# A change to a kernel

A Trainium2 kernel in raw Bass. Each change is traced through the code before it is run; then its result is given, and at the end why.

## The inputs

From the reference program:

~~~python
kernel_name = 'mk_cond_resid_d4_seqx_r2_3bbf1d'
~~~

The reference program's inputs, by name, type and shape:

~~~text
x: float32 [128, 128, 2048]
cond_128: float32 [128, 128]
fside_S_0: float32 [128]
L0_cond_weight: float32 [128, 32, 9]
L0_cond_c_weight: float32 [128, 128]
L1_cond_W0: float32 [128, 128]
L1_cond_b0: float32 [128]
L1_cond_W1: float32 [128, 128]
L1_cond_b1: float32 [128]
L1_cond_W2: float32 [128, 8]
L1_cond_b2: float32 [8]
L1_cond_weight: float32 [8, 128, 128, 1]
L1_cond_bias_k: float32 [8, 128]
L2_cond_weight: float32 [128, 32, 9]
L2_cond_c_weight: float32 [128, 128]
L3_cond_W0: float32 [128, 128]
L3_cond_b0: float32 [128]
L3_cond_W1: float32 [128, 128]
L3_cond_b1: float32 [128]
L3_cond_W2: float32 [128, 8]
L3_cond_b2: float32 [8]
L3_cond_weight: float32 [8, 128, 128, 1]
L3_cond_bias_k: float32 [8, 128]
~~~

## The kernel

This version passes the check below. Parts that the changes do not touch are left out, as marked.

~~~python
from contextlib import ExitStack
import concourse.bass as bass
from concourse import mybir
F32 = mybir.dt.float32
ALU = mybir.AluOpType
ACT = mybir.ActivationFunctionType
AX = mybir.AxisListType
P = 128
GROUPS = 4
CG = P // GROUPS
PH = 4
PAR = 2
BLOCK = PH * PAR
BANK = 512
PB = 2
PRODUCTS = 4
SPREAD = 4
WARMING = 8
EYE_ROW = 1
ONLY_EVEN, BOTH, SIGNED, ONLY_ODD = range(PRODUCTS)
PROD_ORDER = (BOTH, SIGNED, ONLY_EVEN, ONLY_ODD)
A, B_HALF = 0, 1
LOWER, UPPER = slice(0, P // 2), slice(P // 2, P)
LEADING, TRAILING = (0, 1), (2, 3)
CONV_SIGNALS = 8
COPIES = 3
def conditioned_layers(nc, x, wide, bias_k, b2, experts, expert_rows, conv_w, out):
    B, C, L = x.shape
    PAIRS = B // PB
    EXPERTS = bias_k.shape[0]
    R = L // BLOCK
    ROW = R + 1
    XROW = L + BLOCK
    T = PB * ROW
    HALF = PH * T + 1
    SLICE = P * P // PH
    SETS = SLICE // BANK
    LEAD = 2
    assert C == P and B == P and PB * R == BANK and PAR * R == BANK and PAIRS > 4
    mix_dram = [nc.dram_tensor(f"mix_dram{m}", (B, P * P), F32).ap() for m in range(2)]
    with ExitStack() as ctx:
        def sb(name, shape, dtype=F32):
            return ctx.enter_context(nc.sbuf_tensor(name, shape, dtype))
        def sem(name):
            return ctx.enter_context(nc.semaphore(name))
# ... lines 46 to 49 left out
        shared = [sb(f"shared{v}", [P, 2, GROUPS, BANK]) for v in range(2)]
# ... lines 51 to 53 left out
        prod_w = [sb(f"prod_w{v}", [P, PRODUCTS, PH, P]) for v in range(2)]
        bias_table = sb("bias_table", [P, B + 2 * LEAD * PB, 2])
# ... lines 56 to 60 left out
        hid = [{"h": sb(f"h{m}", [P, P]), "h1": sb(f"h1_{m}", [P, P]), "nmax": sb(f"nmax{m}", [P, 1]),
                "exp": sb(f"exp{m}", [P, EXPERTS]), "sum": sb(f"den{m}", [P, 1]), "inv": sb(f"inv{m}", [P, 1]),
                "att": sb(f"att{m}", [P, EXPERTS, SPREAD]), "att_t": sb(f"att_t{m}", [P, B]),
                "beta": sb(f"beta{m}", [P, B])} for m in range(2)]
        psum = ctx.enter_context(nc.psum_tensor("psum", [P, 2, 4, BANK], F32))
# ... lines 66 to 69 left out
        weighted = [early[:, 2 + m].rearrange("p (k o) -> p k o", k=EXPERTS) for m in range(2)]
        centre_taps = [mixw[v][:].rearrange("p b g o -> p (b g o)")[:, 0:BANK].rearrange("p (s c) -> p s c", s=PH)
                       for v in range(2)]
# ... lines 73 to 75 left out
                 outb[:, 0, :], outb[:, 1, :]]
        homes = [h if len(h.shape) == 3 else h.rearrange("p (r c) -> p r c", r=PH) for h in homes]
        AHEAD = 14
        home_of = list(range(10)) + [0, 1, 4, 5, 10, 11]
        LAST_IN_SHARED, LAST_IN_Y, LAST_IN_DIFF = ((6, 7), (10, 11)), ((2, 3), (12, 13)), (8, 9)
        ATT_BANK = ((A, 0), (A, 1))
        wide_at = [0]
        def field(cols):
            wide_at[0] += cols
            return wide_sb[:, wide_at[0] - cols:wide_at[0]]
        emb_sb, eye_sb, small_eye, fside_sb = field(B), field(P), field(CG), field(1)
# ... lines 87 to 91 left out
        small_loaded = sem("small_loaded")
        taps_loaded = [sem(f"taps_loaded{v}") for v in range(2)]
        taps_step = sem("taps_step")
        taps_ready = sem("taps_ready")
        x2_clear = sem("x2_clear")
        edges_clear = sem("edges_clear")
        rows_loaded = [sem(f"rows_loaded{m}") for m in range(2)]
# ... lines 99 to 108 left out
        ctx_pe = sem("ctx_pe")
        beta_ready = sem("beta_ready")
        through_pe = sem("through_pe")
        blended = sem("blended")
        bias_pe = sem("bias_pe")
        bias_ready = sem("bias_ready")
        agg_pe = sem("agg_pe")
        agg_taken = {"act": sem("agg_taken_act"), "dve": sem("agg_taken_dve")}
        agg_stored = [sem(f"agg_stored{j}") for j in range(2 * SETS)]
        picked = sem("picked")
        x_loaded = sem("x_loaded")
        diff_ready = [sem(f"diff_ready{v}") for v in range(2)]
        conv_done = [sem(f"conv_done{v}") for v in range(2)]
        shared_ready = [sem(f"shared_ready{v}") for v in range(2)]
        sums_taken = [sem(f"sums_taken{v}") for v in range(2)]
        y_ready = [sem(f"y_ready{v}") for v in range(2)]
# ... lines 125 to 127 left out
        x2_upper = sem("x2_upper")
        out_upper = sem("out_upper")
        agg_part = sem("agg_part")
        sums_part = sem("sums_part")
        y_part = sem("y_part")
        out_ready = sem("out_ready")
        out_stored = [sem(f"out_stored{b}") for b in range(PB)]
        SMALL_LOADS = 16 * 2
        MIX_LOADS = 16 * PH
        def half_of(j):
            return A if j == 1 else j % 2
        HALVED = (2, 3, 4, 5, 6)
        def taken(j):
            return agg_taken["act"], j + 1
        def upper_taken(j):
            return agg_taken["dve"], HALVED.index(j) + 1
        def same_home_before(j):
            return max(k for k in range(j) if home_of[k] == home_of[j])
        def load_x_on(queue, n):
            for b in range(PB):
                queue.dma_start(xin[:, b * XROW + PH:b * XROW + PH + L], x[PB * n + b]).then_inc(x_loaded, 16)
        def load_mix_on(queue, m, n, home=None):
            home = m if home is None else home
            src = mix_dram[m].rearrange("b (g i o) -> i b g o", g=GROUPS, i=CG)
            for r in range(PH):
                queue.dma_start(mixw[home][CG * r:CG * (r + 1)], src[:, bass.ds(PB * n, PB)]
                                ).then_inc(mix_loaded[home], 16)
        def whole(i):
            return isinstance(i, int)
        def pipeline(eng, step):
            step(0)
            step(1)
            with nc.Fori(2, PAIRS - 2, engines=[eng.engine], hint_back_edge=True) as i:
                step(i)
            for i in range(PAIRS - 2, PAIRS + 2):
                step(i)
        def has_front(i):
            return not (whole(i) and i >= PAIRS)
        def has_middle(i):
            return not (whole(i) and not 1 <= i <= PAIRS)
        def has_back(i):
            return not (whole(i) and i < 2)
        def has_next(i):
            return not (whole(i) and i + 1 >= PAIRS)
        def diff_of(v, kind):
            if v == 0:
                return diff0[:, PROD_ORDER.index(kind)]
            return {BOTH: diff2[:, 0], SIGNED: diff2[:, 1], ONLY_EVEN: diff0[:, 0], ONLY_ODD: diff0[:, 1]}[kind]
        def x2_of(b, phases):
            into = x2[:].rearrange("p (j c) -> p j c", j=PAR)[:, :, 0:PH * T]
            into = into.rearrange("p j (r b m) -> p j r b m", r=PH, b=PB)[:, :, phases, b, 0:R]
            return into, psum[:, b, :, :].rearrange("p r (j m) -> p j r m", j=PAR)[:, :, phases]
        def out_of(b, phases):
            return (outb[:, b, :].rearrange("p (m j r) -> p m j r", j=PAR, r=PH)[:, :, :, phases],
                    psum[:, b, :, :].rearrange("p r (j m) -> p m j r", j=PAR)[:, :, :, phases])
        block = ctx.enter_context(nc.Block())
        @block.sync
        def _(sp):
            def load_taps(v):
                for d, into in enumerate((prod_w[v][:, ONLY_EVEN], centre_taps[v], prod_w[v][:, ONLY_ODD])):
                    sp.dma_start(into, conv_w[v][:, d]).then_inc(taps_loaded[v], 16)
            def load_rows(m):
                sp.wait_ge(rows_clear[m], 1)
                for at, given in ((slice(0, P, SPREAD), slice(0, P // SPREAD)),
                                  (slice(EYE_ROW, P, CG), slice(P // SPREAD, P // SPREAD + PH))):
                    into = rows[m][at, :].rearrange("q (n c) -> q n c", n=SETS)
                    sp.dma_start(into, expert_rows[m][:, given].rearrange("n q c -> q n c")
                                 ).then_inc(rows_loaded[m], 16)
            def columns_of(m, j):
                return mix_dram[m].rearrange("b (r c) -> b r c", r=PH)[:, :, j * BANK:(j + 1) * BANK]
# ... lines 198 to 201 left out
            load_rows(1)
            def store_agg(j):
                m, part = divmod(j, SETS)
                sp.wait_ge(*taken(j))
                if j in HALVED:
                    sp.wait_ge(*upper_taken(j))
                if j == AHEAD:
                    sp.wait_ge(agg_part, 1)
                sp.dma_start(columns_of(m, part), homes[home_of[j]]).then_inc(agg_stored[j], 16)
            for j in range(SETS):
                store_agg(j)
            load_taps(1)
            sp.wait_ge(taps_ready, 1)
            for j in range(SETS):
                sp.wait_ge(agg_stored[j], 16)
            load_mix_on(sp, 0, 0)
            sp.wait_ge(diff_ready[0], PRODUCTS)
            load_x_on(sp, 1)
            for j in range(SETS, AHEAD):
                store_agg(j)
            def step(i):
# ... lines 223 to 225 left out
                if whole(i) and i == 1:
                    for j in range(SETS, 2 * SETS):
                        sp.wait_ge(agg_stored[j], 16)
                    sp.wait_ge(taps_ready, 2)
                    load_mix_on(sp, 1, 0)
                if whole(i) and i == PAIRS:
                    sp.wait_ge(mix_done[0], PB * PAIRS)
# ... lines 233 to 255 left out
        def _(pool):
            pool.memset(rows[1], 0.0).then_inc(rows_clear[1], 1)
            for b in range(PB):
                pool.memset(xin[:, b * XROW:b * XROW + PH], 0.0)
                e = pool.memset(xin[:, b * XROW + PH + L:(b + 1) * XROW], 0.0)
            e.then_inc(edges_clear, 1)
            pool.memset(x2[:], 0.0).then_inc(x2_clear, 1)
            pool.wait_ge(par_loaded, 16)
            step = [0]
            def done(ins):
                step[0] += 1
                ins.then_inc(taps_step, 1)
                pool.wait_ge(taps_step, step[0])
            for v in range(2):
                middle = centre_taps[v]
                w = prod_w[v]
                pool.wait_ge(taps_loaded[v], 16 * 3)
                if v == 1:
                    pool.wait_ge(diff_ready[0], PRODUCTS)
                for s in range(PH):
                    centre = middle[:, s, CG * s:CG * (s + 1)]
                    pool.tensor_tensor(centre, centre, small_eye, ALU.add)
                done(pool.tensor_tensor(w[:, SIGNED], w[:, ONLY_EVEN], w[:, ONLY_ODD], ALU.add))
                pool.tensor_scalar(middle, middle, 0.5, None, ALU.mult)
                done(pool.tensor_scalar(w[:, SIGNED], w[:, SIGNED], 0.5, None, ALU.mult))
                done(pool.tensor_tensor(w[:, BOTH], w[:, SIGNED], middle, ALU.add))
                pool.tensor_tensor(w[:, SIGNED], middle, w[:, SIGNED], ALU.subtract).then_inc(taps_ready, 1)
        @block.tensor
        def _(pe):
            pe.wait_ge(blank, 1)
# ... lines 286 to 303 left out
            def bias_through_experts(m):
                pe.wait_ge(experts_loaded[m], 16)
                for n in range(2):
                    mm = pe.matmul(psum[:, B_HALF, 2 * m + n, :], hid[m]["beta"][:],
                                   expert_sb[m][:, PH * n:PH * (n + 1), :], start=True, stop=True)
                mm.then_inc(through_pe, 1)
# ... lines 310 to 315 left out
                                   hid[m]["att"][:].rearrange("b k f -> b (k f)"), eye_sb,
                                   start=True, stop=True)
                mm.then_inc(mlp_pe, 1)
            def finish_bias(m):
                pe.wait_ge(blended, m + 1)
                into = psum[:, B_HALF, 2 * m, 0:B]
                pe.matmul(into, hid[m]["h"][:], eye_sb, start=True, stop=False)
                pe.matmul(into, eye_sb, hid[m]["beta"][:], start=False, stop=False)
                pe.matmul(into, bias_k_sb[:, m, :], hid[m]["att_t"][0:CG, :], start=False, stop=True
                          ).then_inc(bias_pe, 1)
            def aggregate(m, j, half):
                for r in range(PH):
                    mm = pe.matmul(psum[:, half, r, :], hid[m]["att_t"][CG * r:CG * (r + 1), :],
                                   rows[m][CG * r:CG * (r + 1), j * BANK:(j + 1) * BANK],
                                   start=True, stop=True)
                mm.then_inc(agg_pe, 1)
            pe.wait_ge(att_t_ready, 2)
            pe.wait_ge(rows_loaded[0], 16 * 2)
            aggregate(0, 0, half_of(0))
            bias_through_experts(1)
            pe.wait_ge(*taken(0))
            aggregate(0, 1, half_of(1))
            finish_bias(0)
            finish_bias(1)
            pe.wait_ge(*taken(1))
            aggregate(0, 2, half_of(2))
            pe.wait_ge(bias_ready, 2)
            aggregate(0, 3, half_of(3))
            for j in range(4, AHEAD):
                if j == SETS:
                    pe.wait_ge(rows_loaded[1], 16 * 2)
                pe.wait_ge(*taken(j - 2))
                if j - 2 in HALVED:
                    pe.wait_ge(*upper_taken(j - 2))
                aggregate(j // SETS, j % SETS, half_of(j))
            def nothing():
                pass
            def conv_tile(v, kind, half, s, g, cols, start=False, stop=False):
                at = slice(CG * g, CG * (g + 1))
                moving = diff_of(v, kind).rearrange("p (s b m) -> p s b m", s=PH, b=PB)[at, s, :, 0:R]
                return pe.matmul(psum[cols, half, g, :], prod_w[v][at, kind, s, cols], moving,
                                 start=start, stop=stop, skip_group_check=True)
            def wide_set(v, kind, half, s, groups, start=False, stop=False):
                for g in groups:
                    for cols in (LOWER, UPPER):
                        mm = conv_tile(v, kind, half, s, g, cols, start, stop)
                return mm
            def divided_set(v, s, groups, halves):
                for g in groups:
                    mm = conv_tile(v, ONLY_EVEN, halves[0], s, g, LOWER, stop=s == 1)
                    other = conv_tile(v, ONLY_ODD, halves[1], s + 2, g, UPPER)
                return mm
            def conv(v, n, a_free, b_free, diffs, late, halves=(A, B_HALF), second=nothing, odd=None):
                A, B_HALF = halves
                sem_a, count_a = a_free
                pe.wait_ge(taps_ready, v + 1)
                pe.wait_ge(diff_ready[v], diffs[0])
                pe.wait_ge(sem_a, count_a)
                wide_set(v, BOTH, A, 0, LEADING, start=True)
                late()
                wide_set(v, BOTH, A, 1, LEADING)
                wide_set(v, BOTH, A, 0, TRAILING, start=True)
                second()
                wide_set(v, BOTH, A, 2, LEADING)
                wide_set(v, BOTH, A, 1, TRAILING)
                wide_set(v, BOTH, A, 3, LEADING).then_inc(conv_done[v], 1)
                wide_set(v, BOTH, A, 2, TRAILING)
                sem_b, count_b = b_free
                pe.wait_ge(diff_ready[v], diffs[1])
                pe.wait_ge(sem_b, count_b)
                wide_set(v, SIGNED, B_HALF, 0, LEADING, start=True)
                wide_set(v, BOTH, A, 3, TRAILING).then_inc(conv_done[v], 1)
                for s in range(1, PH):
                    mm = wide_set(v, SIGNED, B_HALF, s, LEADING)
                    if s == PH - 1:
                        mm.then_inc(conv_done[v], 1)
                    wide_set(v, SIGNED, B_HALF, s - 1, TRAILING, start=s == 1)
                pe.wait_ge(diff_ready[v], diffs[2])
                pe.wait_ge(shared_ready[v], COPIES * n + 1)
                wide_set(v, ONLY_EVEN, A, 3, LEADING)
                wide_set(v, SIGNED, B_HALF, 3, TRAILING).then_inc(conv_done[v], 1)
                wide_set(v, ONLY_EVEN, A, 2, LEADING)
                wide_set(v, ONLY_EVEN, A, 3, TRAILING)
                pe.wait_ge(shared_ready[v], COPIES * n + 2)
                if odd is not None:
                    pe.wait_ge(diff_ready[v], odd)
                divided_set(v, 0, LEADING, halves)
                wide_set(v, ONLY_EVEN, A, 2, TRAILING)
                divided_set(v, 1, LEADING, halves).then_inc(conv_done[v], 1)
                pe.wait_ge(shared_ready[v], COPIES * n + 3)
                divided_set(v, 0, TRAILING, halves)
                wide_set(v, ONLY_ODD, B_HALF, 0, LEADING)
                divided_set(v, 1, TRAILING, halves).then_inc(conv_done[v], 1)
                wide_set(v, ONLY_ODD, B_HALF, 1, LEADING, stop=True).then_inc(conv_done[v], 1)
                wide_set(v, ONLY_ODD, B_HALF, 0, TRAILING)
            def conv_tail(v, half=B_HALF):
                wide_set(v, ONLY_ODD, half, 1, TRAILING, stop=True).then_inc(conv_done[v], 1)
            def mix_set(m, half, b, g, rows_at, home=None):
                home = m if home is None else home
                for r in rows_at:
                    at = slice(CG * r, CG * (r + 1))
                    for cols in (LOWER, UPPER):
                        mm = pe.matmul(psum[cols, half, r, :], mixw[home][at, b, g, cols], y[home][at, :, g, b, :],
                                       start=g == 0, stop=g == GROUPS - 1)
                return mm
            def mix(m, n, a_free, a_free_trailing, b_free, late, parts=False):
                if parts:
                    pe.wait_ge(y_part, 2)
                else:
                    pe.wait_ge(y_ready[m], 2 * n + 2)
                pe.wait_ge(mix_loaded[m], MIX_LOADS * (n + 1))
                pe.wait_ge(*a_free)
                mix_set(m, A, 0, 0, LEADING)
                late()
                mix_set(m, A, 0, 1, LEADING)
                pe.wait_ge(*a_free_trailing)
                mix_set(m, A, 0, 0, TRAILING)
                if parts:
                    pe.wait_ge(y_ready[m], 2)
                for g in range(2, GROUPS):
                    mix_set(m, A, 0, g, LEADING)
                    mix_set(m, A, 0, g - 1, TRAILING)
                pe.wait_ge(*b_free)
                mix_set(m, B_HALF, 1, 0, LEADING)
                mix_set(m, A, 0, GROUPS - 1, TRAILING).then_inc(mix_done[m], 1)
                for g in range(1, GROUPS):
                    mix_set(m, B_HALF, 1, g, LEADING)
                    mix_set(m, B_HALF, 1, g - 1, TRAILING)
            def half_mix(b, home, late, second=nothing):
                mix_set(1, b, b, 0, LEADING, home)
                late()
                mix_set(1, b, b, 1, LEADING, home)
                second()
                mix_set(1, b, b, 0, TRAILING, home)
                for g in range(2, GROUPS):
                    mix_set(1, b, b, g, LEADING, home)
                    mix_set(1, b, b, g - 1, TRAILING, home)
            def half_mix_tail(b, home):
                mix_set(1, b, b, GROUPS - 1, TRAILING, home).then_inc(mix_done[1], 1)
            def mix_tail(m):
                mix_set(m, B_HALF, 1, GROUPS - 1, TRAILING).then_inc(mix_done[m], 1)
            def front(i):
                if whole(i) and i == 0:
                    conv(0, 0, taken(AHEAD - 2), taken(AHEAD - 1), (1, 2, 4), nothing)
                else:
                    conv(0, i, (x2_ready, PB * (i - 1) + 1), (x2_ready, PB * (i - 1) + 2),
                         (PRODUCTS * i + (1 if whole(i) and i == 1 else 3),
                          PRODUCTS * i + (2 if whole(i) and i == 1 else 4),
                          PRODUCTS * i + (3 if whole(i) and i == 1 else 4)), lambda: mix_tail(0),
                         odd=PRODUCTS * i + 4 if whole(i) and i == 1 else None)
            def last(i):
                n = i - 2
                if has_front(i):
                    mix(1, n, (sums_taken[0], COPIES * i + 1), (sums_taken[0], COPIES * i + 2),
                        (sums_taken[0], COPIES * i + 3), lambda: conv_tail(0))
            def last_two():
                n = PAIRS - 1
                pe.wait_ge(y_ready[1], 2 * n)
                pe.wait_ge(mix_loaded[1], MIX_LOADS * n)
                pe.wait_ge(x2_ready, PB * PAIRS - 1)
                half_mix(0, 1, lambda: mix_tail(0))
                pe.wait_ge(x2_upper, 1)
                conv(1, n, (x2_ready, PB * PAIRS), (out_ready, PB * (n - 1) + 1),
                     (PRODUCTS * n + 1, PRODUCTS * n + 3, PRODUCTS * n + 4), lambda: half_mix_tail(0, 1),
                     halves=(B_HALF, A), odd=PRODUCTS * n + 5, second=lambda: pe.wait_ge(diff_ready[1], PRODUCTS * n + 2))
                pe.wait_ge(sums_taken[1], COPIES * n + 1)
                half_mix(1, 1, lambda: conv_tail(1, A), lambda: pe.wait_ge(sums_taken[1], COPIES * n + 2))
                pe.wait_ge(y_ready[1], 2 * n + 3)
                pe.wait_ge(mix_loaded[0], MIX_LOADS * (PAIRS + 1))
                half_mix(0, 0, lambda: half_mix_tail(1, 1), lambda: pe.wait_ge(y_ready[1], 2 * n + 4))
                pe.wait_ge(out_ready, PB * n)
                half_mix(1, 0, lambda: half_mix_tail(0, 0))
                half_mix_tail(1, 0)
            def middle(i):
# ... lines 490 to 492 left out
                    conv(1, n, (out_ready, PB * (i - 2) + 1), (out_ready, PB * (i - 2) + 2), diffs,
                         lambda: mix_tail(1))
                else:
                    conv(1, n, (sums_taken[0], COPIES * i + 2), (sums_taken[0], COPIES * i + 3), diffs,
                         lambda: conv_tail(0))
            def first_mix(i):
                if whole(i) and i == 0:
                    mix(0, 0, (agg_part, 1), taken(AHEAD), taken(AHEAD + 1), nothing, parts=True)
                else:
                    mix(0, i, (sums_taken[1], COPIES * (i - 1) + 1), (sums_taken[1], COPIES * (i - 1) + 2),
                        (sums_taken[1], COPIES * (i - 1) + 3), lambda: conv_tail(1))
            def step(i):
                if has_front(i):
                    front(i)
                if whole(i) and i == 0:
                    conv_tail(0)
                    for j in range(AHEAD, 2 * SETS):
                        pe.wait_ge(sums_taken[0], 2 + j - AHEAD)
                        aggregate(j // SETS, j % SETS, half_of(j))
                if whole(i) and i >= PAIRS:
                    if i == PAIRS:
                        last_two()
                    return
# ... lines 516 to 523 left out
        def _(act):
# ... lines 525 to 537 left out
            for m in range(2):
                act.wait_ge(max_ready, 1 + m)
                nc.scalar.activation(hid[m]["exp"][:], psum[:, A, 2 + m, 0:EXPERTS], ACT.Exp, bias=hid[m]["nmax"][:],
                                     accum_out=hid[m]["sum"][:]).then_inc(mlp_act, 1)
            def take_agg(j):
                act.wait_ge(agg_pe, j + 1)
                if 10 <= j < AHEAD:
                    act.wait_ge(agg_stored[same_home_before(j)], 16)
                if j == AHEAD:
                    nc.scalar.copy(homes[home_of[j]][:, 0:2], psum[:, half_of(j), 0:2, :]).then_inc(agg_part, 1)
                    nc.scalar.copy(homes[home_of[j]][:, 2:4], psum[:, half_of(j), 2:4, :]).then_inc(agg_taken["act"], 1)
                    return
                rows_here = slice(0, PH // 2 if j in HALVED else PH)
                nc.scalar.copy(homes[home_of[j]][:, rows_here], psum[:, half_of(j), rows_here, :]
                               ).then_inc(agg_taken["act"], 1)
            for j in range(AHEAD):
                take_agg(j)
            def take_sums(v, n, halves=(A, B_HALF), home=None):
                A, B_HALF = halves
                home = v if home is None else home
                done = CONV_SIGNALS * n
                if not (whole(n) and n == 0):
                    act.wait_ge(y_ready[v], 2 * n)
                else:
                    act.wait_ge(agg_stored[LAST_IN_SHARED[v][0]], 16)
                act.wait_ge(conv_done[v], done + 2)
                nc.scalar.copy(shared[v][:, 0], psum[:, A, :, :]).then_inc(shared_ready[v], 1)
                into = y[home][:].rearrange("p j g b m -> p j g (b m)")
                if whole(n) and n == 0:
                    act.wait_ge(agg_stored[LAST_IN_SHARED[v][1]], 16)
                act.wait_ge(conv_done[v], done + 3)
                nc.scalar.copy(shared[v][:, 1, 0:2], psum[:, B_HALF, 0:2, :]).then_inc(shared_ready[v], 1)
                act.wait_ge(conv_done[v], done + 4)
                nc.scalar.copy(shared[v][:, 1, 2:4], psum[:, B_HALF, 2:4, :]).then_inc(shared_ready[v], 1)
                if whole(n) and n == 0:
                    for j in LAST_IN_Y[v]:
                        act.wait_ge(agg_stored[j], 16)
                act.wait_ge(conv_done[v], done + 5)
                nc.scalar.copy(into[:, 0, 0:2], psum[:, A, 0:2, :]).then_inc(sums_taken[v], 1)
                act.wait_ge(conv_done[v], done + 6)
                nc.scalar.copy(into[:, 0, 2:4], psum[:, A, 2:4, :]).then_inc(sums_taken[v], 1)
                if whole(n) and v == 1 and n == PAIRS - 1:
                    act.wait_ge(conv_done[v], done + 7)
                    nc.scalar.copy(into[:, 1, 0:2], psum[:, B_HALF, 0:2, :]).then_inc(sums_taken[v], 1)
                    act.wait_ge(conv_done[v], done + 8)
                    nc.scalar.copy(into[:, 1, 2:4], psum[:, B_HALF, 2:4, :]).then_inc(sums_taken[v], 1)
                    return
                if whole(n) and v == 0 and n == 0:
                    act.wait_ge(conv_done[v], 7)
                    nc.scalar.copy(into[:, 1, 0:2], psum[:, B_HALF, 0:2, :]).then_inc(sums_part, 1)
                    act.wait_ge(conv_done[v], 8)
                    nc.scalar.copy(into[:, 1, 2:4], psum[:, B_HALF, 2:4, :]).then_inc(sums_taken[v], 1)
                    return
                act.wait_ge(conv_done[v], done + 8)
                nc.scalar.copy(into[:, 1], psum[:, B_HALF, :, :]).then_inc(sums_taken[v], 1)
            def give_out(i, b, phases=slice(0, PH)):
                n = i - 2
                act.wait_ge(mix_done[1], PB * n + b + 1)
                if not (whole(i) and i == 2):
                    act.wait_ge(out_stored[b], 16 * n)
                nc.scalar.activation(*out_of(b, phases), ACT.Identity, bias=bias_now[:, b, 1:2]).then_inc(out_ready, 1)
            def step(i):
# ... lines 600 to 603 left out
                            act.wait_ge(x2_upper, 1)
                    else:
                        act.wait_ge(out_ready, PB * (i - 2))
                act.wait_ge(bias_ready, 2)
                nc.scalar.copy(bias_now[:], bias_table[:, bass.ds(PB * i, (LEAD + 1) * PB), :]).then_inc(picked, 1)
                act.wait_ge(picked, i + 1)
                if has_front(i):
                    take_sums(0, i)
                if whole(i) and i == 0:
                    for j in range(AHEAD, 2 * SETS):
                        take_agg(j)
                if whole(i) and i >= PAIRS:
                    give_out(i, 0)
                    if i == PAIRS:
# ... lines 618 to 640 left out
        def _(dve):
            chain = [0]
            def link(ins):
                chain[0] += 1
                ins.then_inc(dve_step, 1)
                dve.wait_ge(dve_step, chain[0])
            def diff_of_xin(n, kinds):
                dve.wait_ge(x_loaded, 16 * PB * (n + 1))
                eighths = xin[:].rearrange("p (m c) -> p m c", c=BLOCK)
                at = [eighths[:, q // 2:q // 2 + T - 1, PH * (q % 2):PH * (q % 2 + 1)] for q in range(4)]
                make_diffs(0, at, kinds, lambda kind: diff_of(0, kind).rearrange(
                    "p (s c) -> p c s", s=PH)[:, 0:T - 1, :])
            def diff_of_x2(n, kinds):
                dve.wait_ge(x2_ready, PB * (n + 1))
                if whole(n) and n == 0:
                    for j in LAST_IN_DIFF:
                        dve.wait_ge(agg_stored[j], 16)
                size = PH * T - 1
                at = [x2[:, start:start + size] for start in (HALF - 1, 0, HALF, 1)]
                make_diffs(1, at, kinds, lambda kind: diff_of(1, kind)[:, 0:size])
            def make_diffs(v, at, kinds, into):
                for kind in kinds:
                    in0, in1, op = {ONLY_EVEN: (at[0], at[2], ALU.subtract), BOTH: (at[1], at[2], ALU.add),
                                    SIGNED: (at[2], at[1], ALU.subtract), ONLY_ODD: (at[3], at[1], ALU.subtract)}[kind]
                    nc.vector.tensor_tensor(into(kind), in0, in1, op).then_inc(diff_ready[v], 1)
# ... lines 666 to 683 left out
            for m in range(2):
                h = hid[m]
                dve.wait_ge(mlp_act, 5 + m)
                link(nc.vector.reciprocal(h["inv"][:], h["sum"][:]))
                nc.vector.tensor_scalar(h["att"][:, :, 0], h["exp"][:], h["inv"][:], None, ALU.mult).then_inc(att_ready, 1)
            for m in range(2):
                dve.wait_ge(mlp_pe, 7 + m)
                half, bank = ATT_BANK[m]
                nc.vector.tensor_copy(hid[m]["att_t"][:], psum[:, half, bank, 0:B]).then_inc(att_t_ready, 1)
            for m in range(2):
                dve.wait_ge(through_pe, m + 1)
                link(nc.vector.tensor_tensor(
                    weighted[m], psum[:, B_HALF, 2 * m:2 * m + 2, :].rearrange("p n (k o) -> p (n k) o", o=P),
                    hid[m]["att"][:, :, 0:1].to_broadcast([P, EXPERTS, P]), ALU.mult))
                nc.vector.tensor_reduce(hid[m]["h"][:], weighted[m].rearrange("p k o -> p o k"), AX.X, ALU.add
                                        ).then_inc(blended, 1)
            for m in range(2):
                dve.wait_ge(bias_pe, m + 1)
                nc.vector.tensor_copy(bias_table[:, LEAD * PB:LEAD * PB + B, m], psum[:, B_HALF, 2 * m, 0:B]
                                      ).then_inc(bias_ready, 1)
            for j in HALVED:
                dve.wait_ge(agg_pe, j + 1)
                nc.vector.tensor_copy(homes[home_of[j]][:, PH // 2:PH], psum[:, half_of(j), PH // 2:PH, :]
                                      ).then_inc(agg_taken["dve"], 1)
            dve.wait_ge(edges_clear, 1)
            diff_of_xin(0, (BOTH, SIGNED, ONLY_EVEN, ONLY_ODD))
            def outputs(v, n, home=None):
                home = v if home is None else home
                flat = y[home][:].rearrange("p j g b m -> p j (g b m)")
                kept = shared[v][:].rearrange("p j g c -> p j (g c)")
                dve.wait_ge(shared_ready[v], COPIES * n + 3)
                if whole(n) and v == 0 and n == 0:
                    lead, trail = slice(0, GROUPS // 2 * BANK), slice(GROUPS // 2 * BANK, GROUPS * BANK)
                    dve.wait_ge(sums_taken[v], 1)
                    nc.vector.tensor_tensor(flat[:, 0, lead], flat[:, 0, lead], kept[:, 1, lead], ALU.subtract
                                            ).then_inc(y_part, 1)
                    dve.wait_ge(sums_taken[v], 2)
                    nc.vector.tensor_tensor(flat[:, 0, trail], flat[:, 0, trail], kept[:, 1, trail], ALU.subtract
                                            ).then_inc(y_ready[v], 1)
                    dve.wait_ge(sums_part, 1)
                    nc.vector.tensor_tensor(flat[:, 1, lead], flat[:, 1, lead], kept[:, 0, lead], ALU.add
                                            ).then_inc(y_part, 1)
                    dve.wait_ge(sums_taken[v], 3)
                    nc.vector.tensor_tensor(flat[:, 1, trail], flat[:, 1, trail], kept[:, 0, trail], ALU.add
                                            ).then_inc(y_ready[v], 1)
                    return
                if whole(n) and v == 1 and n == PAIRS - 1:
                    mid = GROUPS // 2 * BANK
                    dve.wait_ge(sums_taken[v], COPIES * n + 1)
                    nc.vector.tensor_tensor(flat[:, 0, 0:mid], flat[:, 0, 0:mid], kept[:, 1, 0:mid], ALU.subtract
                                            ).then_inc(y_ready[v], 1)
                    dve.wait_ge(sums_taken[v], COPIES * n + 2)
                    nc.vector.tensor_tensor(flat[:, 0, mid:], flat[:, 0, mid:], kept[:, 1, mid:], ALU.subtract
                                            ).then_inc(y_ready[v], 1)
                    dve.wait_ge(sums_taken[v], COPIES * n + 3)
                    nc.vector.tensor_tensor(flat[:, 1, 0:mid], flat[:, 1, 0:mid], kept[:, 0, 0:mid], ALU.add
                                            ).then_inc(y_ready[v], 1)
                    dve.wait_ge(sums_taken[v], COPIES * n + 4)
                    nc.vector.tensor_tensor(flat[:, 1, mid:], flat[:, 1, mid:], kept[:, 0, mid:], ALU.add
                                            ).then_inc(y_ready[v], 1)
                    return
                dve.wait_ge(sums_taken[v], COPIES * n + 2)
                nc.vector.tensor_tensor(flat[:, 0], flat[:, 0], kept[:, 1], ALU.subtract).then_inc(y_ready[v], 1)
                dve.wait_ge(sums_taken[v], COPIES * n + 3)
                nc.vector.tensor_tensor(flat[:, 1], flat[:, 1], kept[:, 0], ALU.add).then_inc(y_ready[v], 1)
            def last_diffs():
                n = PAIRS - 1
                dve.wait_ge(mix_done[0], PB * PAIRS)
                dve.wait_ge(picked, PAIRS)
                nc.vector.tensor_scalar(*x2_of(1, slice(PH // 2, PH)), bias_now[:, 2 * PB + 1, 0:1], None, ALU.add
                                        ).then_inc(x2_upper, 1)
                dve.wait_ge(x2_ready, PB * PAIRS)
                size, mid = PH * T - 1, PH // 2 * T
                for at in (slice(0, mid), slice(mid, size)):
                    if at.start:
                        dve.wait_ge(x2_upper, 1)
                    nc.vector.tensor_tensor(diff_of(1, BOTH)[:, at], x2[:, at], x2[:, HALF + at.start:HALF + at.stop],
                                            ALU.add).then_inc(diff_ready[1], 1)
                diff_of_x2(n, (SIGNED, ONLY_EVEN, ONLY_ODD))
            def last_out():
                dve.wait_ge(mix_done[1], PB * PAIRS)
                dve.wait_ge(picked, PAIRS + 2)
                dve.wait_ge(out_stored[1], 16 * (PAIRS - 1))
                nc.vector.tensor_scalar(*out_of(1, slice(PH // 2, PH)), bias_now[:, 1, 1:2], None, ALU.add
                                        ).then_inc(out_upper, 1)
# ... lines 769 to 798 left out
def kernel(x, cond_128, fside_S_0, L0_cond_weight, L0_cond_c_weight, L1_cond_W0, L1_cond_b0, L1_cond_W1, L1_cond_b1,
# ... lines 800 to 806 left out
    def give(name, a):
        a = np.ascontiguousarray(a)
        arrays[name] = a
        return nc.dram_tensor(name, a.shape, mybir.dt.from_np(a.dtype), kind="ExternalInput").ap()
# ... lines 811 to 823 left out
    def expert_rows(w, eye):
        w = np.asarray(w)[..., 0].transpose(0, 2, 1)
        w = w.reshape(w.shape[0], 4, 8, -1).transpose(2, 1, 0, 3).reshape(8, 4 * w.shape[0], -1)
        return np.concatenate([w, eye.reshape(4, 8, -1).transpose(1, 0, 2)], axis=1)
    def expert_matrices(w):
        return np.asarray(w)[..., 0].transpose(2, 0, 1)
    def col(a):
        return np.asarray(a).reshape(-1, 1)
# ... lines 832 to 839 left out
    args = {
# ... lines 841 to 849 left out
        "out": nc.dram_tensor("out", x.shape, F32, kind="ExternalOutput").ap(),
# ... lines 851 to 855 left out
~~~

## The check

Each version is built for the chip and then run in the instruction-level simulator with its race detector on. The run must end, and the outputs must be finite and agree with the reference within bounds. A version can fail by a data race, a semaphore race, a deadlock, NaN or inf, wrong values, a read of memory that it has not written, or a refusal by the build. The simulator fills memory that was never written with NaN and refuses most reads of bytes that still belong to an earlier tile.

## Change 1, to the kernel above

~~~diff
--- before.py
+++ after.py
@@ -76,8 +76,8 @@
                  outb[:, 0, :], outb[:, 1, :]]
         homes = [h if len(h.shape) == 3 else h.rearrange("p (r c) -> p r c", r=PH) for h in homes]
         AHEAD = 14
-        home_of = list(range(10)) + [0, 1, 4, 5, 10, 11]
-        LAST_IN_SHARED, LAST_IN_Y, LAST_IN_DIFF = ((6, 7), (10, 11)), ((2, 3), (12, 13)), (8, 9)
+        home_of = [0, 1, 4, 5, 2, 3, 6, 7, 8, 9, 0, 1, 4, 5, 10, 11]
+        LAST_IN_SHARED, LAST_IN_Y, LAST_IN_DIFF = ((6, 7), (10, 11)), ((4, 5), (12, 13)), (8, 9)
         ATT_BANK = ((A, 0), (A, 1))
         wide_at = [0]
         def field(cols):
@@ -109,6 +109,7 @@
         ctx_pe = sem("ctx_pe")
         beta_ready = sem("beta_ready")
         through_pe = sem("through_pe")
+        weighed = sem("weighed")
         blended = sem("blended")
         bias_pe = sem("bias_pe")
         bias_ready = sem("bias_ready")
@@ -128,19 +129,20 @@
         x2_upper = sem("x2_upper")
         out_upper = sem("out_upper")
         agg_part = sem("agg_part")
-        sums_part = sem("sums_part")
         y_part = sem("y_part")
         out_ready = sem("out_ready")
         out_stored = [sem(f"out_stored{b}") for b in range(PB)]
         SMALL_LOADS = 16 * 2
         MIX_LOADS = 16 * PH
         def half_of(j):
-            return A if j == 1 else j % 2
-        HALVED = (2, 3, 4, 5, 6)
+            return j % 2
+        HALVED = tuple(range(1, 9))
         def taken(j):
             return agg_taken["act"], j + 1
         def upper_taken(j):
             return agg_taken["dve"], HALVED.index(j) + 1
+        def sums(v, n, k):
+            return sums_taken[v], COPIES * (n if v else n - 1) + k
         def same_home_before(j):
             return max(k for k in range(j) if home_of[k] == home_of[j])
         def load_x_on(queue, n):
@@ -208,9 +210,11 @@
                 if j == AHEAD:
                     sp.wait_ge(agg_part, 1)
                 sp.dma_start(columns_of(m, part), homes[home_of[j]]).then_inc(agg_stored[j], 16)
-            for j in range(SETS):
+            for j in range(SETS // 2):
                 store_agg(j)
             load_taps(1)
+            for j in range(SETS // 2, SETS):
+                store_agg(j)
             sp.wait_ge(taps_ready, 1)
             for j in range(SETS):
                 sp.wait_ge(agg_stored[j], 16)
@@ -266,20 +270,22 @@
                 step[0] += 1
                 ins.then_inc(taps_step, 1)
                 pool.wait_ge(taps_step, step[0])
-            for v in range(2):
-                middle = centre_taps[v]
-                w = prod_w[v]
-                pool.wait_ge(taps_loaded[v], 16 * 3)
-                if v == 1:
-                    pool.wait_ge(diff_ready[0], PRODUCTS)
-                for s in range(PH):
-                    centre = middle[:, s, CG * s:CG * (s + 1)]
-                    pool.tensor_tensor(centre, centre, small_eye, ALU.add)
-                done(pool.tensor_tensor(w[:, SIGNED], w[:, ONLY_EVEN], w[:, ONLY_ODD], ALU.add))
-                pool.tensor_scalar(middle, middle, 0.5, None, ALU.mult)
-                done(pool.tensor_scalar(w[:, SIGNED], w[:, SIGNED], 0.5, None, ALU.mult))
-                done(pool.tensor_tensor(w[:, BOTH], w[:, SIGNED], middle, ALU.add))
-                pool.tensor_tensor(w[:, SIGNED], middle, w[:, SIGNED], ALU.subtract).then_inc(taps_ready, 1)
+            for m in range(2):
+                pool.wait_ge(weighed, m + 1)
+                e = weighted[m]
+                done(pool.tensor_tensor(e[:, 0:4], e[:, 0:4], e[:, 4:8], ALU.add))
+                done(pool.tensor_tensor(e[:, 0:2], e[:, 0:2], e[:, 2:4], ALU.add))
+                pool.tensor_tensor(hid[m]["h"][:], e[:, 0], e[:, 1], ALU.add).then_inc(blended, 1)
+            middle, w = centre_taps[0], prod_w[0]
+            pool.wait_ge(taps_loaded[0], 16 * 3)
+            for s in range(PH):
+                centre = middle[:, s, CG * s:CG * (s + 1)]
+                pool.tensor_tensor(centre, centre, small_eye, ALU.add)
+            done(pool.tensor_tensor(w[:, SIGNED], w[:, ONLY_EVEN], w[:, ONLY_ODD], ALU.add))
+            pool.tensor_scalar(middle, middle, 0.5, None, ALU.mult)
+            done(pool.tensor_scalar(w[:, SIGNED], w[:, SIGNED], 0.5, None, ALU.mult))
+            done(pool.tensor_tensor(w[:, BOTH], w[:, SIGNED], middle, ALU.add))
+            pool.tensor_tensor(w[:, SIGNED], middle, w[:, SIGNED], ALU.subtract).then_inc(taps_ready, 1)
         @block.tensor
         def _(pe):
             pe.wait_ge(blank, 1)
@@ -316,9 +322,10 @@
                                    hid[m]["att"][:].rearrange("b k f -> b (k f)"), eye_sb,
                                    start=True, stop=True)
                 mm.then_inc(mlp_pe, 1)
+            bias_through_experts(1)
             def finish_bias(m):
                 pe.wait_ge(blended, m + 1)
-                into = psum[:, B_HALF, 2 * m, 0:B]
+                into = psum[:, A, m, 0:B]
                 pe.matmul(into, hid[m]["h"][:], eye_sb, start=True, stop=False)
                 pe.matmul(into, eye_sb, hid[m]["beta"][:], start=False, stop=False)
                 pe.matmul(into, bias_k_sb[:, m, :], hid[m]["att_t"][0:CG, :], start=False, stop=True
@@ -332,16 +339,9 @@
             pe.wait_ge(att_t_ready, 2)
             pe.wait_ge(rows_loaded[0], 16 * 2)
             aggregate(0, 0, half_of(0))
-            bias_through_experts(1)
-            pe.wait_ge(*taken(0))
+            pe.wait_ge(weighed, 2)
             aggregate(0, 1, half_of(1))
-            finish_bias(0)
-            finish_bias(1)
-            pe.wait_ge(*taken(1))
-            aggregate(0, 2, half_of(2))
-            pe.wait_ge(bias_ready, 2)
-            aggregate(0, 3, half_of(3))
-            for j in range(4, AHEAD):
+            for j in range(2, AHEAD):
                 if j == SETS:
                     pe.wait_ge(rows_loaded[1], 16 * 2)
                 pe.wait_ge(*taken(j - 2))
@@ -466,8 +466,7 @@
             def last(i):
                 n = i - 2
                 if has_front(i):
-                    mix(1, n, (sums_taken[0], COPIES * i + 1), (sums_taken[0], COPIES * i + 2),
-                        (sums_taken[0], COPIES * i + 3), lambda: conv_tail(0))
+                    mix(1, n, sums(0, i, 1), sums(0, i, 2), sums(0, i, 3), lambda: conv_tail(0))
             def last_two():
                 n = PAIRS - 1
                 pe.wait_ge(y_ready[1], 2 * n)
@@ -493,7 +492,7 @@
                     conv(1, n, (out_ready, PB * (i - 2) + 1), (out_ready, PB * (i - 2) + 2), diffs,
                          lambda: mix_tail(1))
                 else:
-                    conv(1, n, (sums_taken[0], COPIES * i + 2), (sums_taken[0], COPIES * i + 3), diffs,
+                    conv(1, n, sums(0, i, 2), sums(0, i, 3), diffs,
                          lambda: conv_tail(0))
             def first_mix(i):
                 if whole(i) and i == 0:
@@ -507,8 +506,13 @@
                 if whole(i) and i == 0:
                     conv_tail(0)
                     for j in range(AHEAD, 2 * SETS):
-                        pe.wait_ge(sums_taken[0], 2 + j - AHEAD)
+                        pe.wait_ge(y_part, 1 + j - AHEAD)
+                        pe.wait_ge(y_ready[0], 1 + j - AHEAD)
                         aggregate(j // SETS, j % SETS, half_of(j))
+                    pe.wait_ge(agg_part, 1)
+                    for m in range(2):
+                        finish_bias(m)
+                    pe.wait_ge(bias_ready, 2)
                 if whole(i) and i >= PAIRS:
                     if i == PAIRS:
                         last_two()
@@ -543,6 +547,8 @@
                 act.wait_ge(agg_pe, j + 1)
                 if 10 <= j < AHEAD:
                     act.wait_ge(agg_stored[same_home_before(j)], 16)
+                if j == LAST_IN_Y[0][1]:
+                    act.wait_ge(blended, 2)
                 if j == AHEAD:
                     nc.scalar.copy(homes[home_of[j]][:, 0:2], psum[:, half_of(j), 0:2, :]).then_inc(agg_part, 1)
                     nc.scalar.copy(homes[home_of[j]][:, 2:4], psum[:, half_of(j), 2:4, :]).then_inc(agg_taken["act"], 1)
@@ -569,6 +575,8 @@
                 nc.scalar.copy(shared[v][:, 1, 0:2], psum[:, B_HALF, 0:2, :]).then_inc(shared_ready[v], 1)
                 act.wait_ge(conv_done[v], done + 4)
                 nc.scalar.copy(shared[v][:, 1, 2:4], psum[:, B_HALF, 2:4, :]).then_inc(shared_ready[v], 1)
+                if whole(n) and v == 0 and n == 0:
+                    return
                 if whole(n) and n == 0:
                     for j in LAST_IN_Y[v]:
                         act.wait_ge(agg_stored[j], 16)
@@ -580,12 +588,6 @@
                     act.wait_ge(conv_done[v], done + 7)
                     nc.scalar.copy(into[:, 1, 0:2], psum[:, B_HALF, 0:2, :]).then_inc(sums_taken[v], 1)
                     act.wait_ge(conv_done[v], done + 8)
-                    nc.scalar.copy(into[:, 1, 2:4], psum[:, B_HALF, 2:4, :]).then_inc(sums_taken[v], 1)
-                    return
-                if whole(n) and v == 0 and n == 0:
-                    act.wait_ge(conv_done[v], 7)
-                    nc.scalar.copy(into[:, 1, 0:2], psum[:, B_HALF, 0:2, :]).then_inc(sums_part, 1)
-                    act.wait_ge(conv_done[v], 8)
                     nc.scalar.copy(into[:, 1, 2:4], psum[:, B_HALF, 2:4, :]).then_inc(sums_taken[v], 1)
                     return
                 act.wait_ge(conv_done[v], done + 8)
@@ -604,14 +606,19 @@
                             act.wait_ge(x2_upper, 1)
                     else:
                         act.wait_ge(out_ready, PB * (i - 2))
-                act.wait_ge(bias_ready, 2)
+                if whole(i) and i == 0:
+                    take_sums(0, 0)
+                    take_agg(AHEAD)
+                    for m in range(2):
+                        act.wait_ge(bias_pe, m + 1)
+                        nc.scalar.copy(bias_table[:, LEAD * PB:LEAD * PB + B, m], psum[:, A, m, 0:B]
+                                       ).then_inc(bias_ready, 1)
+                    take_agg(AHEAD + 1)
+                    act.wait_ge(bias_ready, 2)
                 nc.scalar.copy(bias_now[:], bias_table[:, bass.ds(PB * i, (LEAD + 1) * PB), :]).then_inc(picked, 1)
                 act.wait_ge(picked, i + 1)
-                if has_front(i):
+                if has_front(i) and not (whole(i) and i == 0):
                     take_sums(0, i)
-                if whole(i) and i == 0:
-                    for j in range(AHEAD, 2 * SETS):
-                        take_agg(j)
                 if whole(i) and i >= PAIRS:
                     give_out(i, 0)
                     if i == PAIRS:
@@ -692,40 +699,42 @@
                 nc.vector.tensor_copy(hid[m]["att_t"][:], psum[:, half, bank, 0:B]).then_inc(att_t_ready, 1)
             for m in range(2):
                 dve.wait_ge(through_pe, m + 1)
-                link(nc.vector.tensor_tensor(
+                nc.vector.tensor_tensor(
                     weighted[m], psum[:, B_HALF, 2 * m:2 * m + 2, :].rearrange("p n (k o) -> p (n k) o", o=P),
-                    hid[m]["att"][:, :, 0:1].to_broadcast([P, EXPERTS, P]), ALU.mult))
-                nc.vector.tensor_reduce(hid[m]["h"][:], weighted[m].rearrange("p k o -> p o k"), AX.X, ALU.add
-                                        ).then_inc(blended, 1)
-            for m in range(2):
-                dve.wait_ge(bias_pe, m + 1)
-                nc.vector.tensor_copy(bias_table[:, LEAD * PB:LEAD * PB + B, m], psum[:, B_HALF, 2 * m, 0:B]
-                                      ).then_inc(bias_ready, 1)
+                    hid[m]["att"][:, :, 0:1].to_broadcast([P, EXPERTS, P]), ALU.mult).then_inc(weighed, 1)
             for j in HALVED:
                 dve.wait_ge(agg_pe, j + 1)
+                if j == LAST_IN_Y[0][1]:
+                    dve.wait_ge(blended, 2)
                 nc.vector.tensor_copy(homes[home_of[j]][:, PH // 2:PH], psum[:, half_of(j), PH // 2:PH, :]
                                       ).then_inc(agg_taken["dve"], 1)
             dve.wait_ge(edges_clear, 1)
             diff_of_xin(0, (BOTH, SIGNED, ONLY_EVEN, ONLY_ODD))
+            middle, w = centre_taps[1], prod_w[1]
+            dve.wait_ge(taps_loaded[1], 16 * 3)
+            link(nc.vector.tensor_tensor(w[:, SIGNED], w[:, ONLY_EVEN], w[:, ONLY_ODD], ALU.add))
+            for s in range(PH):
+                centre = middle[:, s, CG * s:CG * (s + 1)]
+                e = nc.vector.tensor_tensor(centre, centre, small_eye, ALU.add)
+            link(e)
+            link(nc.vector.tensor_tensor(w[:, BOTH], w[:, SIGNED], middle, ALU.add))
+            link(nc.vector.tensor_scalar(w[:, BOTH], w[:, BOTH], 0.5, None, ALU.mult))
+            nc.vector.tensor_tensor(w[:, SIGNED], middle, w[:, BOTH], ALU.subtract).then_inc(taps_ready, 1)
             def outputs(v, n, home=None):
                 home = v if home is None else home
                 flat = y[home][:].rearrange("p j g b m -> p j (g b m)")
                 kept = shared[v][:].rearrange("p j g c -> p j (g c)")
                 dve.wait_ge(shared_ready[v], COPIES * n + 3)
                 if whole(n) and v == 0 and n == 0:
-                    lead, trail = slice(0, GROUPS // 2 * BANK), slice(GROUPS // 2 * BANK, GROUPS * BANK)
-                    dve.wait_ge(sums_taken[v], 1)
-                    nc.vector.tensor_tensor(flat[:, 0, lead], flat[:, 0, lead], kept[:, 1, lead], ALU.subtract
-                                            ).then_inc(y_part, 1)
-                    dve.wait_ge(sums_taken[v], 2)
-                    nc.vector.tensor_tensor(flat[:, 0, trail], flat[:, 0, trail], kept[:, 1, trail], ALU.subtract
-                                            ).then_inc(y_ready[v], 1)
-                    dve.wait_ge(sums_part, 1)
-                    nc.vector.tensor_tensor(flat[:, 1, lead], flat[:, 1, lead], kept[:, 0, lead], ALU.add
-                                            ).then_inc(y_part, 1)
-                    dve.wait_ge(sums_taken[v], 3)
-                    nc.vector.tensor_tensor(flat[:, 1, trail], flat[:, 1, trail], kept[:, 0, trail], ALU.add
-                                            ).then_inc(y_ready[v], 1)
+                    for j in LAST_IN_Y[0]:
+                        dve.wait_ge(agg_stored[j], 16)
+                    for half, parity, op in ((A, 0, ALU.subtract), (B_HALF, 1, ALU.add)):
+                        for part, made in enumerate((y_part, y_ready[0])):
+                            at = slice(GROUPS // 2 * part, GROUPS // 2 * (part + 1))
+                            dve.wait_ge(conv_done[0], 5 + 2 * parity + part)
+                            nc.vector.tensor_tensor(
+                                y[0][:, parity].rearrange("p g b m -> p g (b m)")[:, at], psum[:, half, at, :],
+                                shared[0][:, 1 - parity, at], op).then_inc(made, 1)
                     return
                 if whole(n) and v == 1 and n == PAIRS - 1:
                     mid = GROUPS // 2 * BANK
@@ -742,9 +751,9 @@
                     nc.vector.tensor_tensor(flat[:, 1, mid:], flat[:, 1, mid:], kept[:, 0, mid:], ALU.add
                                             ).then_inc(y_ready[v], 1)
                     return
-                dve.wait_ge(sums_taken[v], COPIES * n + 2)
+                dve.wait_ge(*sums(v, n, 2))
                 nc.vector.tensor_tensor(flat[:, 0], flat[:, 0], kept[:, 1], ALU.subtract).then_inc(y_ready[v], 1)
-                dve.wait_ge(sums_taken[v], COPIES * n + 3)
+                dve.wait_ge(*sums(v, n, 3))
                 nc.vector.tensor_tensor(flat[:, 1], flat[:, 1], kept[:, 0], ALU.add).then_inc(y_ready[v], 1)
             def last_diffs():
                 n = PAIRS - 1
~~~

### Trace

1. Hunks, in order.
- `home_of`: jobs 2,3 go to homes 4,5 and jobs 4,5 to homes 2,3; `LAST_IN_Y[0]` becomes (4,5).
- New semaphore `weighed`; `sums_part` is gone.
- `half_of` is j%2; `HALVED` is 1..8; `sums()` offsets `sums_taken[0]` by one trip.
- SP: `load_taps(1)` moves to after `store_agg(3)`.
- Pool: sums the weighted experts into `h` and prepares taps 0 only.
- PE: `bias_through_experts(1)` moves earlier; `finish_bias` moves after aggregate 15 and into half A, banks 0 and 1.
- ACT: writes `bias_table`; `take_sums(0,0)` ends after the shared copies.
- DVE: `weighed`; more halved copies; prepares taps 1 and increments `taps_ready`; first outputs read PSUM directly.

2. Homes. Do repeated homes still wait for the right store? `same_home_before` gives 10→0, 11→1, 12→2 and 13→3. Homes 4,5 are last used by 12,13, and homes 2,3 by 4,5. Both agree with `LAST_IN_Y`. The weighted experts sit in `early[:, 2 + m]`, whose definition is left out. The new guards on `blended` ≥ 2 stand at j=5 (home 3) on both ACT and DVE. Consistent as far as printed.

3. PE rotation. Aggregate 0 writes half A after `att_t_ready` ≥ 2. Aggregate 1 writes half B, where `bias_through_experts` left its products, after `weighed` ≥ 2, meaning both DVE reads are complete. Job 2 waits for ACT's `taken(0)`; 0 is not in `HALVED`. Job 3 waits for `taken(1)` and DVE count 1. Job 10 waits for DVE count 8, and job 13 for `taken(11)`. ACT copies banks 0,1 and DVE banks 2,3 of a half, which are different banks. Closed by `pe.wait_ge(*upper_taken(j - 2))`.

4. Pool reduction. With 8 experts, `e[:, 0:4]` plus `e[:, 4:8]`, then 2 plus 2, then 1 plus 1, each separated by `done`. The operands are in SBUF, legal for Pool. The first read waits for `weighed`; `blended` counts 1 and 2, both from Pool. Closed.

5. Does the start of step 0 deadlock? PE runs conv(0,0). ACT gives three `shared_ready` increments and returns. DVE waits for `conv_done[0]` 5, 6, 7, 8 and increments `y_part` and `y_ready[0]` alternately. PE's aggregate 14 waits for 1 and 1, aggregate 15 for 2 and 2; `conv_tail(0)` has already given signal 8. ACT's `take_agg(14)` gives `agg_part`, PE runs `finish_bias`, and ACT copies and increments `bias_ready`. ACT then takes 15, whose aggregate precedes `finish_bias` in PE order. No cycle in the printed lines; where `outputs(0, 0)` is called is left out.

6. PSUM in `finish_bias`: half A, banks 0 and 1, after `agg_part` ≥ 1, which means ACT has read banks 0,1 of job 14. The second copy reads banks 2,3. The following mix begins after `bias_ready` ≥ 2. No collision.

7. Counts for `sums_taken[0]`: trip 0 now gives none, so trip 1 gives 1..3. `sums(0,1,k)` = 3·0+k, and for i=PAIRS-1 it is 3(PAIRS-2)+k. `sums(1,n,k)` keeps 3n+k. Correct. For n=0 the early `return` avoids a negative count.

8. The early `load_taps(1)` writes `prod_w[1]` and `mixw[1]`. Whether `rows[0]` or the expert matrices share those bytes is in left-out lines, so nothing is concluded.

9. The taps arithmetic on DVE. SIGNED = even + odd; the centre gets the eye; BOTH = (SIGNED + middle)·0.5; SIGNED = middle − BOTH. The old values were BOTH = 0.5·sum + 0.5·middle and SIGNED = 0.5·middle − 0.5·sum. The new SIGNED is middle − 0.5·sum − 0.5·middle, the same. Each dependent pair is separated by `link`. Correct.

10. Who increments `taps_ready`, and which waits may be met by which increment? Pool gives one after taps 0, DVE another after taps 1. Waits for 1 stand in SP, `sp.wait_ge(taps_ready, 1)`, and in PE, `pe.wait_ge(taps_ready, v + 1)` with v=0. They mean "taps 0 are ready".
Before the change both increments came from Pool in program order, so count 1 was always taps 0. Is DVE's increment now behind Pool's? DVE waits for `agg_pe` 9, `blended` 2, `edges_clear`, `x_loaded` and `taps_loaded[1]` 48. `blended` 2 comes from Pool before it begins taps 0. `edges_clear` is earlier still. `taps_loaded[1]` comes from SP after `store_agg(3)`, before SP's own wait for `taps_ready`. `agg_pe` 9 comes from PE before conv(0,0). None follows Pool's `taps_ready` increment. Where the first x load is issued is left out, but nothing printed ties it to taps 0.

11. Consequence: if `taps_loaded[0]` or the Pool work is late, DVE's increment satisfies the wait for 1. PE then reads `prod_w[0]` half made, and SP's `load_mix_on(sp, 0, 0)` overwrites `mixw[0]`, where `centre_taps[0]` lies. The Trainium skill's overview says engines run in parallel and synchronize only through semaphores, so likely timing gives no order. The waits for 2 are sound, as they need both increments. The split signals `agg_taken` (act/dve) and `x2_ready`/`x2_upper` keep one semaphore per engine, so they do not have this ambiguity.

12. Weighing: the structure, counts and arithmetic otherwise close. The one printed fault is a wait for `taps_ready` ≥ 1 that unordered increments of two engines can meet. It holds whatever the actual timing. In the usual timing Pool finishes first and values would be right, so the forecast is a semaphore race report, ahead of any data race that could follow from it.

Verdict before the run: it fails with a semaphore race (chance of passing: 14 in 100).

### Result

The version failed with a semaphore race.

~~~text
SemaphoreRace: DVE (I-2826) increments semaphore 105:taps_ready from 1 to 2 and is not ordered after SP (I-95)'s wait for it >= 1, which can be met by Pool (I-298) (incremented it to 1) and also by this update: on hardware the wait may pass after either.
~~~

## Trying a fix

Steps 10 and 11 found it: DVE (I-2826) is the taps 1 increment of `taps_ready`, from 1 to 2; SP (I-95) waits for 1, meant for Pool (I-298). Ordering DVE's increment after Pool's covers SP's and PE's waits alike and keeps the total of 2.

~~~diff
--- before.py
+++ after.py
@@ -720,4 +720,5 @@
             link(nc.vector.tensor_tensor(w[:, BOTH], w[:, SIGNED], middle, ALU.add))
             link(nc.vector.tensor_scalar(w[:, BOTH], w[:, BOTH], 0.5, None, ALU.mult))
+            dve.wait_ge(taps_ready, 1)
             nc.vector.tensor_tensor(w[:, SIGNED], middle, w[:, BOTH], ALU.subtract).then_inc(taps_ready, 1)
             def outputs(v, n, home=None):
~~~

DVE's new wait can be met only by Pool, because DVE's own increment follows it. That increment is then ordered after the one that each wait for 1 counted, which is safe. Pool's taps 0 work waits for nothing that DVE makes later in the printed lines, so no cycle appears, and waits for 2 keep their meaning. The remaining risk is a second fault hidden by this one, likely in the aliasing or left-out callers. Chance of passing: 85 in 100.

The patched version passed the check.

The run confirms that with the added wait the version passes; the patched version was not run on a chip. The patch cures the fault: DVE's increment now follows the one that each wait for 1 counts. It gives up the freedom of DVE's last taps 1 subtract to finish before Pool's taps 0. A semaphore per tap set, declared at `taps_ready = sem("taps_ready")`, would keep that freedom; no run in the document tested it.

## Why change 1 failed

A wait for at least a count names no engine; a later increment that could also meet it is safe only when ordered after the wait or after the increments it counted. Before the change, Pool's `for v in range(2)` loop gave that order. On a chip (not run), with Pool late, `load_mix_on(sp, 0, 0)` may overwrite `mixw[0]`, and `conv(0, ...)` may read an unfinished `prod_w[0]`: the Trainium skill's architecture page says that engines synchronize only through semaphores.

The trace in hindsight. Steps 10 and 11 decided it. Recounted: `agg_pe` 9 for job 8, 48 for the taps loads, DVE count 8 for job 10, and signal 8 from `conv_tail(0)` all hold. Step 2 (`early`), step 5 (the call of `outputs`), step 8 (aliases of `rows[0]`) and step 10 (the first x load) rested on left-out lines, as they said. Step 11's pair `x2_ready`/`x2_upper` also leans on unprinted increments of `x2_ready`, and step 12's usual timing was a guess, though the message does show Pool first in that run. The patched version adds one wait and leaves the rest of the change in place, so its pass settles those open doubts for the check, not for a chip.

To carry over. When work that one engine did in sequence is divided between two engines, check every counter both now increment by 1: a wait for the lower count no longer says which part is finished unless the other part's increment is ordered after the one that the wait counts, or after the wait itself.
